# A change to a kernel

A Trainium2 kernel in raw Bass. Each change is traced through the code before it is run; then its result is given, and at the end why.

## The inputs

From the reference program:

~~~python
kernel_name = 'mk_decoder_postln_d1_seqx_r4_bd1d26'
~~~

The reference program's inputs, by name, type and shape:

~~~text
x: float32 [16, 256, 256]
ctx_1024: float32 [16, 256, 256]
L0_attn_wq: float32 [256, 256]
L0_attn_bq: float32 [256]
L0_attn_wk: float32 [256, 256]
L0_attn_bk: float32 [256]
L0_attn_wv: float32 [256, 256]
L0_attn_bv: float32 [256]
L0_attn_wo: float32 [256, 256]
L0_attn_bo: float32 [256]
L0_attn_w1: float32 [16, 256]
L0_attn_b1: float32 [256]
L0_attn_w2: float32 [256, 16]
L0_attn_b2: float32 [16]
L0_attn_hadamard: float32 [8, 8]
L0_attn_rot: float32 [16, 8, 3]
L0_xattn_wq1: float32 [16, 16, 16]
L0_xattn_wk1: float32 [16, 16, 16]
L0_xattn_wq2: float32 [16, 16, 16]
L0_xattn_wk2: float32 [16, 16, 16]
L0_xattn_wv: float32 [16, 16, 16]
L0_xattn_wo: float32 [256, 256]
L0_xattn_gain: float32 []
L0_ffn_router_w: float32 [256, 4]
L0_ffn_router_b: float32 [4]
L0_ffn_load_balancer: float32 [4]
L0_ffn_sw_w1: float32 [256, 1024]
L0_ffn_sw_w3: float32 [256, 1024]
L0_ffn_sw_w2: float32 [1024, 256]
L0_ffn_me_eq_w: float32 [256, 256]
L0_ffn_me_eq_b: float32 [256]
L0_ffn_me_wv: float32 [256, 256]
L0_ffn_me_bv: float32 [256]
L0_ffn_me_wo: float32 [256, 256]
L0_ffn_me_bo: float32 [256]
L0_ffn_me_c1w: float32 [256, 512]
L0_ffn_me_c1b: float32 [512]
L0_ffn_me_c2w: float32 [512, 256]
L0_ffn_me_c2b: float32 [256]
L0_ffn_ce_syn_w: float32 [256, 256]
L0_ffn_ce_syn_b: float32 [256]
L0_ffn_ce_wv: float32 [256, 256]
L0_ffn_ce_bv: float32 [256]
L0_ffn_ce_wo: float32 [256, 256]
L0_ffn_ce_bo: float32 [256]
L0_ffn_ce_n1g: float32 [256]
L0_ffn_ce_n1b: float32 [256]
L0_ffn_ce_f1w: float32 [256, 512]
L0_ffn_ce_f1b: float32 [512]
L0_ffn_ce_f2w: float32 [512, 256]
L0_ffn_ce_f2b: float32 [256]
L0_ffn_ce_n2g: float32 [256]
L0_ffn_ce_n2b: float32 [256]
L0_ffn_ce_gen_w: float32 [256, 256]
L0_ffn_ce_gen_b: float32 [256]
L0_ffn_ml_w1: float32 [256, 1024]
L0_ffn_ml_b1: float32 [1024]
L0_ffn_ml_w2: float32 [1024, 256]
L0_ffn_ml_b2: float32 [256]
~~~

## The kernel

This version passes the check below. Parts that the changes do not touch are left out, as marked.

~~~python
from contextlib import ExitStack
from concourse import mybir
F32 = mybir.dt.float32
F32R = mybir.dt.float32r
ALU = mybir.AluOpType
ACT = mybir.ActivationFunctionType
AX = mybir.AxisListType
NP = 8
TOK = 512
EPS = 1e-5
SPARE = 163840
TWO_PI = 6.283185307179586
CONST = {}
def const_columns():
    at = 0
    for name, n in (("ident", 128), ("sre", 32), ("sim", 32), ("hones", 16), ("hmask", 32), ("lomask", 1), ("second", 1), ("others", 1),
# ... lines 17 to 25 left out
    def wait_ge(self, sem, count):
        if count > self.at.get(sem.name, 0):
            self.e.wait_ge(sem, count)
            self.at[sem.name] = count
# ... lines 30 to 33 left out
    def done(self, ins):
        ins.then_inc(self.sem, 1)
        self.counts[self.sem.name] = self.counts.get(self.sem.name, 0) + 1
    def wait(self):
        self.w.wait_ge(self.sem, self.counts.get(self.sem.name, 0))
class Serial:
    counts = {}
    last = []
    def __init__(self, w):
        self.w = w
    def wait(self):
        if self.last:
            self.w.wait_ge(*self.last[0])
    def done(self, ins, sem):
        ins.then_inc(sem, 1)
        self.counts[sem.name] = self.counts.get(sem.name, 0) + 1
        self.last[:] = [(sem, self.counts[sem.name])]
# ... lines 51 to 66 left out
def f32(ap):
    return ap.bitcast(F32)
def mm(e, o, l, r, start, stop):
    return e.matmul(o, l, r, start=start, stop=stop, skip_group_check=True)
def mm3(e, o, lh, ll, rh, rl, first, last):
    mm(e, o, lh, rh, first, False)
    mm(e, o, lh, rl, False, False)
    return mm(e, o, ll, rh, False, last)
def dma(e, o, i, sem):
    e.dma_start(o, i).then_inc(sem, 16)
class Mem:
    def __init__(self, nc, ctx, a, out):
        self.nc, self.ctx, self.a, self.out = nc, ctx, a, out
        self.PP = [ctx.enter_context(nc.psum_tensor(f"ps{i}", [128, 2, 512], F32)) for i in range(4)]
        self.P = [self.PP[i // 2][:, i % 2, :] for i in range(8)]
        self.C = self.sbt(ctx, "C", [128, NCONST])
        self.X1 = self.sbt(ctx, "X1", [128, 32, 256])
        self.nhalf = self.sbt(ctx, "nhalf", [128, 16])
# ... lines 85 to 92 left out
        Serial.last.clear()
# ... lines 94 to 112 left out
    if J not in SOON_STEPS:
        return ()
    return range(SOON_STEPS.get(J - 1, FIRST_STEP - 1) + 1, SOON_STEPS[J] + 1)
def phase_a(M):
    nc, a, P, PP, X1, C, ident, nhalf = M.nc, M.a, M.P, M.PP, M.X1, M.C, M.ident, M.nhalf
    NIT = 2 * NP
    NJ = 4 * NIT
# ... lines 120 to 123 left out
    QS0 = put("QS", [128, 2, 3, TOK], F32R)
    QS1 = Place(M, SPARE)("QS1", [128, 2, 3, TOK], F32R)
    ST = {i: put(f"ST{i}", [128, 8, TOK], F32R) for i in (1, 2, 0)}
# ... lines 127 to 130 left out
    wvo = put("wvo", [128, 2, 2, 256])
# ... lines 132 to 145 left out
    BO = put("BO", [128, 256])
# ... lines 147 to 161 left out
    AG = put("AG", [128, 4, 2])
    RS = put("RS", [128, 4])
# ... lines 164 to 169 left out
    d_wts = M.sem("a_wts")
    d_bo = M.sem("a_bo")
    d_xm = M.sem("a_xm")
    d_st = [[M.sem(f"a_st{i}_{c}") for c in range(2)] for i in range(3)]
    d_s0 = [M.sem(f"a_s0_{k}") for k in range(4)]
# ... lines 175 to 193 left out
    dve_init = M.sem("a_dve_init")
    dve_x = M.sem("a_dve_x")
    dve_xs = M.sem("a_dve_xs")
    dve_qs = M.sem("a_dve_qs")
# ... lines 198 to 211 left out
    pool_hi = M.sem("a_pool_hi")
    pool_rs = M.sem("a_pool_rs")
# ... lines 214 to 221 left out
    def tile(n):
        return QS1 if n == 1 else QS0
# ... lines 224 to 238 left out
    def means2_due(J):
        return due(J, 10, 16, NP // 2)
    def stacked(w, n, c):
        if n:
            w.wait_ge(d_st[n % 3][c], 128 * (n // 3 + (n % 3 > 0)))
# ... lines 244 to 254 stand in the diff
            w.wait_ge(dve_x, 2 * p)
            w.wait_ge(dve_xs, p)
            dma(e, XT[:, :, :], xT[:, :, p * TOK:(p + 1) * TOK], d_xt)
        def stack(n, c):
            i = n % 3
            w.wait_ge(dve_qs, 4 * n + 2 * c + 2)
            w.wait_ge(pe_w1, 16 * (n - 2))
            w.wait_ge(pool_hi, 2 * n + c + 1)
            for h in range(8):
                dma(e, f32(ST[i][64 * c:64 * c + 48, h, :]), f32(tile(n)[16 * h:16 * h + 16, c, :, :]), d_st[i][c])
        dma(e, rot[:, :], a["rotP"], d_rot)
        dma(e, raw[:, 1, :, :], a["wk"].rearrange("(c p) n -> p c n", c=2), d_wk)
        load_x(0)
        for o, i in ((bqk[:, :, :], a["bqkv"]), (w1r[:, :], a["w1s"]), (b1c[:, :], a["b1c"]), (w2T[:, :, :], a["w2T"]),
                     (hri[:, :, :], a["hri"]), (b2c[:, :], a["b2c"])):
            dma(e, o, i, d_wts)
        dma(e, raw[:, 0, :, :], a["wq"].rearrange("(c p) n -> p c n", c=2), d_wq)
# ... lines 272 to 284 stand in the diff
            p = exp_due(J)
            if p is not None:
                w.wait_ge(act_tx, p + 1)
                w.wait_ge(pe_att, p - 1)
                for b in range(2):
                    r = 64 * (p % 2) + 32 * b
                    dma(e, TA[r:r + 16, :].rearrange("s (g t) -> s g t", g=4), TX[64 * b:64 * b + 64, :], d_ta)
# ... lines 292 to 295 left out
            if p is not None:
                w.wait_ge(dve_sm, p + 1)
                w.wait_ge(dve_tx, p)
                for b in range(2):
                    dma(e, WS[64 * b:64 * b + 64, :, :], SM[32 * b:32 * b + 16, :, :, :].rearrange("s g m t -> s g (m t)"), d_ws)
            p = due(J, 11, 8, NP)
            if p is not None:
                w.wait_ge(dve_x1, 2 * p)
                w.wait_ge(dve_wqk, 2)
                dma(e, XM[:, :, :], x_tm[:, 4 * p:4 * p + 4, :], d_xm)
# ... lines 306 to 311 stand in the diff
                first(EARLY_LOADS.index(J))
            for s in soon(J):
                step(s)
    def tensor(e, first, step):
        w = Passed(e)
# ... lines 317 to 319 left out
        def project(n, c, b, free):
# ... lines 321 to 324 left out
            for k in range(2):
                t = mm3(e, P[b][:, :], wqk[:, k1, 0, k, 128 * c:128 * c + 128], wqk[:, k1, 1, k, 128 * c:128 * c + 128],
                        XH[p % 2][:, k, 0, :], XH[p % 2][:, k, 1, :], k == 0, k == 1)
            t.then_inc(pe_proj, 1)
            return dve_qs, 4 * n + 2 * c + 2
        def means(m, free):
            w.wait_ge(d_wts, 128)
            w.wait_ge(dve_xs, 2 * m + 2)
            w.wait_ge(*free)
            for c in range(2):
                for k in range(2):
                    t = mm(e, P[6][:, 4 * c:4 * c + 4], wvo[:, 0, k, 128 * c:128 * c + 128], XS[:, k, :], c == 0 and k == 0, k == 1)
            t.then_inc(pe_mv, 1)
            return dve_mm, 2 * m + 1
        def means2(m, free):
            w.wait_ge(dve_mm, 2 * m + 2)
            w.wait_ge(*free)
            for k in range(2):
                for b in range(4):
                    t = mm(e, P[6][32 * b:32 * b + 32, 0:256], MM[:, k, b, :], wvo[:, 1, k, :], k == 0, k == 1)
            t.then_inc(pe_mb, 1)
            return dve_mb, m + 1
        def w1(s):
# ... lines 348 to 353 left out
            else:
                w.wait_ge(d_s0[q // 2], 64)
            w.wait_ge(act_th, s - 2)
            for c in range(2):
                t = mm(e, P[2 * b + c][:, :], w1s[64 * c:64 * c + 48, 128 * half:128 * half + 128], ST[n % 3][64 * c:64 * c + 48, q, :], True, True)
# ... lines 359 to 424 left out
        w.wait_ge(d_wts, 96)
# ... lines 426 to 433 left out
        for J in PERIODS:
# ... lines 435 to 483 left out
            u = last_due(J)
            if u is not None:
                free[7] = attend_last(u, free[7])
    def scalar(e, first, step_b):
        w = Passed(e)
# ... lines 489 to 495 stand in the diff
            w.wait_ge(pe_w1, s + 1)
            w.wait_ge(pe_w2, s // 4 - 1)
            e.activation(H1[s % 8][:, :, :], PP[s % 3][:, :, :], ACT.Tanh, bias=b1c[:, half:half + 1], scale=1.0).then_inc(act_th, 1)
        def square(n):
            w.wait_ge(pe_qe, n + 1)
            w.wait_ge(pe_qq, n)
            e.activation(SQ[:, :], P[7][:, :], ACT.Square, bias=0.0, scale=1.0).then_inc(act_sq, 1)
        for J in PERIODS:
# ... lines 504 to 527 left out
    def vector(e, first, step):
        w = Passed(e)
        seq = Chain(w, dve_seq)
        def split_x(p, k):
# ... lines 532 to 538 left out
            else:
# ... lines 540 to 542 left out
                e.tensor_reduce(XS[:, :, q:q + 2], XT[:, :, :].rearrange("q c (b t) -> q c b t", b=2), AX.X, ALU.add).then_inc(dve_xs, 1)
        def attended(p, u, b):
            w.wait_ge(pe_att, p + 1 + (u if p == NP - 1 else 0))
            w.wait_ge(d_xm, 16 * (p + 1))
            x1 = X1[:, 4 * p + 2 * u:4 * p + 2 * u + 2, :]
            e.tensor_tensor(x1, P[b][:, :].rearrange("q (v n) -> q v n", v=2), XM[:, 2 * u:2 * u + 2, :], ALU.add).then_inc(dve_x1, 1)
        def project(n, c, b):
            bias = bqk[:, 1 - n % 2, c:c + 1]
            w.wait_ge(d_wts, 96)
            w.wait_ge(pe_proj, 2 * n + c + 1)
            QS = tile(n)
            if n > 1:
                stacked(w, n - 1 if n > 2 else 0, c)
            e.tensor_scalar(QS[:, c, 0, :], P[b][:, :], bias, None, ALU.add).then_inc(dve_qs, 1)
            w.wait_ge(dve_qs, 4 * n + 2 * c + 1)
            e.scalar_tensor_tensor(out=QS[:, c, 1, :], in0=P[b][:, :], scalar=bias, in1=f32(QS[:, c, 0, :]),
                                   op0=ALU.add, op1=ALU.subtract).then_inc(dve_qs, 1)
        def angles():
            w.wait_ge(d_rot, 16)
            e.tensor_scalar(ang[:, 0, :], rot[:, :], 0.5, TWO_PI / 4, ALU.mult, ALU.add)
            seq.done(e.tensor_scalar(ang[:, 1, :], rot[:, :], 0.5, None, ALU.mult))
            seq.wait()
            seq.done(e.tensor_scalar(neg[:, :, :], ang[:, :, :], 1.0 / TWO_PI, None, ALU.mult))
# ... lines 566 to 570 left out
            seq.done(e.scalar_tensor_tensor(out=ang[:, :, :], in0=angf[:, :, :], scalar=-TWO_PI, in1=ang[:, :, :], op0=ALU.mult, op1=ALU.add))
            for sign, op in ((-1.0, ALU.is_gt), (1.0, ALU.is_lt)):
                seq.wait()
                seq.done(e.tensor_scalar(neg[:, :, :], ang[:, :, :], -sign * TWO_PI / 2, sign * TWO_PI, op, ALU.mult))
                seq.wait()
                seq.done(e.tensor_tensor(ang[:, :, :], ang[:, :, :], neg[:, :, :], ALU.add))
# ... lines 577 to 593 left out
        seq.done(e.tensor_scalar(lom[:, :], M.const("lomask"), -1.0, None, ALU.mult))
        seq.wait()
        e.scalar_tensor_tensor(out=w1s[:, :], in0=f32(w1h[:, :]), scalar=lom[:, 0:1], in1=w1r[:, :], op0=ALU.mult, op1=ALU.add).then_inc(dve_w1s, 1)
# ... lines 597 to 603 left out
        e.memset(TA[:, :], 1.0).then_inc(dve_init, 1)
        e.memset(MM[:, :, :, :], 0.0).then_inc(dve_init, 1)
        e.memset(BO[:, :], 0.0).then_inc(dve_init, 1)
        w.wait_ge(act_trig, 1)
        for k, name in ((0, "sre"), (1, "sim")):
            t = e.tensor_tensor(cs[:, k, :, :], M.const(name).unsqueeze(1).to_broadcast([128, 16, 32]),
                                trg[:, k, :].unsqueeze(2).to_broadcast([128, 16, 32]), ALU.mult)
# ... lines 611 to 617 left out
        def products(n):
# ... lines 619 to 621 left out
            e.tensor_scalar(SM[:, :, 0, :], low.rearrange("q (g t) -> q g t", g=4), KM[:, 0:1], None, ALU.mult)
            e.tensor_scalar(SM[:, :, 1, :], low.rearrange("q (g t) -> q g t", g=4), KM[:, 1:2], None, ALU.mult).then_inc(dve_sm, 1)
        for J in PERIODS:
            j = J - 2
            if 0 <= j <= NJ - 2:
                w.wait_ge(pe_w2, j + 1)
                w.wait_ge(pe_qe, j // 4)
                e.tensor_scalar(EE[:, j % 4, :], P[6][:, :], b2p[:, 0:1], None, ALU.add).then_inc(dve_ee, 1)
# ... lines 630 to 634 left out
            if m is not None:
                w.wait_ge(pe_mv, m + 1)
                e.tensor_scalar(MV[:, 0, :], P[6][:, 0:4], 1.0 / 256, bqk[:, 2, 0:1], ALU.mult, ALU.add)
                e.tensor_scalar(MV[:, 1, :], P[6][:, 4:8], 1.0 / 256, bqk[:, 2, 1:2], ALU.mult, ALU.add).then_inc(dve_mm, 1)
                w.wait_ge(dve_mm, 2 * m + 1)
                w.wait_ge(pe_mb, m)
                w.wait_ge(dve_init, 3)
                e.tensor_tensor(MM[:, :, :, 0:16], M.const("hmask").rearrange("q (c h) -> q c h", c=2).unsqueeze(2).to_broadcast([128, 2, 4, 16]),
                                MV[:, :, :].unsqueeze(3).to_broadcast([128, 2, 4, 16]), ALU.mult).then_inc(dve_mm, 1)
# ... lines 644 to 650 left out
            if m is not None:
                w.wait_ge(pe_mb, m + 1)
                w.wait_ge(pe_att, 2 * m)
                w.wait_ge(d_bo, 64)
                e.tensor_tensor(MB[:, :], P[6][:, 0:256], BO[:, :], ALU.add).then_inc(dve_mb, 1)
# ... lines 656 to 668 left out
            if p is not None:
# ... lines 670 to 673 left out
                seq.done(e.tensor_tensor(RC[:, :, :], RC[:, :, :], WS[:, :, :], ALU.mult))
# ... lines 675 to 684 left out
            if p is not None:
                w.wait_ge(dve_x1, 2 * p + 2)
                for v in range(4):
                    t = e.bn_stats(BN[:, v, :], X1[:, 4 * p + v, :])
# ... lines 689 to 692 left out
                for v in range(4):
                    t = e.bn_aggr(AG[:, v, :], BN[:, v, :])
                t.then_inc(dve_ag, 1)
            p = due(J, 25, 8, POOL_NORM)
            if p is not None:
                w.wait_ge(pool_rs, p + 1)
                for v in range(4):
                    t = e.tensor_scalar(X1[:, 4 * p + v, :], X1[:, 4 * p + v, :], AG[:, v, 0:1], RS[:, v:v + 1], ALU.subtract, ALU.mult)
                t.then_inc(dve_nrm, 1)
    def gpsimd(e, first, step):
        w = Passed(e)
        one = Serial(w)
        one.done(e.memset(zero[:, :], 0.0), pool_zero)
        one.done(e.memset(nhalf[:, :], -0.5), pool_seq)
        def again(n, c):
            w.wait_ge(dve_qs, 4 * n + 2 * c + 1)
# ... lines 709 to 711 left out
            one.done(e.tensor_copy(tile(n)[:, c, 2, :], f32(tile(n)[:, c, 0, :])), pool_hi)
# ... lines 713 to 715 left out
        for J in PERIODS:
# ... lines 717 to 737 left out
    ends = {"xs": (dve_xs, NP), "stack": [(d_st[0][c], 128 * 5) for c in range(2)], "nrm": normalised, "w1": pe_w1, "w2": (pe_w2, NJ),
# ... lines 739 to 746 left out
def phase_b(M, a_end):
    nc, a, P, PP, X1, ident, nhalf = M.nc, M.a, M.P, M.PP, M.X1, M.ident, M.nhalf
# ... lines 749 to 755 left out
    wo = put("wob", [128, 2, 2, 256], F32R)
# ... lines 757 to 788 left out
    AG = put("AGb", [128, 4, 2])
    RS = put("RSb", [128, 4])
# ... lines 791 to 829 left out
    act_g = M.sem("b_act_g")
# ... lines 831 to 997 left out
    def tensor(e):
# ... lines 999 to 1009 left out
        def prep_k(B, m):
# ... lines 1011 to 1014 left out
            mm3(e, P[7], G[:, m, c, 0, :], G[:, m, c, 1, :], CH[p % 2][:, c, 0, :], CH[p % 2][:, c, 1, :], True, True).then_inc(pe_k, 1)
# ... lines 1016 to 1178 left out
    def scalar(e):
# ... lines 1180 to 1182 left out
        def first():
# ... lines 1184 to 1187 left out
            t.then_inc(act_g, 1)
# ... lines 1189 to 1238 left out
    def vector(e):
# ... lines 1240 to 1244 left out
        def first():
            after(w, "stack")
            w.wait_ge(act_g, 1)
# ... lines 1248 to 1251 left out
            seq.done(e.tensor_scalar(ngain[:, :], M.gcol[:, :], -1.0, None, ALU.mult))
            seq.wait()
            e.scalar_tensor_tensor(out=gains[:, :], in0=M.const("second"), scalar=ngain[:, 0:1], in1=M.const("others"),
                                   op0=ALU.mult, op1=ALU.add).then_inc(dve_gain, 1)
            w.wait_ge(d_w, 32)
            w4 = bd[:, 4, :, :].rearrange("p c (h e) -> p (c h) e", e=16)
            seq.done(e.tensor_reduce(VM[:, :], w4, AX.X, ALU.add))
            seq.wait()
            seq.done(e.tensor_scalar(VM[:, :], VM[:, :], 1.0 / 16, None, ALU.mult))
# ... lines 1261 to 1266 left out
        def step(s):
            o = out_due(s - 1)
            if o is not None:
# ... lines 1270 to 1273 left out
                x2 = X1[:, tile:tile + n, :]
                e.tensor_tensor(x2, x2, P[6][:, 0:256 * n].rearrange("p (v f) -> p v f", v=n), ALU.add).then_inc(dve_x2, n)
            o = turn_o_due(s - 1)
            if o is not None:
# ... lines 1278 to 1283 left out
                e.tensor_tensor(PR[:, :, 8 * f:8 * f + 8, :], v7[:, :, :, 0:16],
                                ZR[:, :, :, :].rearrange("p q h m -> p q (h m)").unsqueeze(3).to_broadcast([128, 2, 8, 16]), ALU.mult).then_inc(dve_pr, 1)
# ... lines 1286 to 1299 left out
            if u is not None:
                w.wait_ge(act_oq, u + 1)
                w.wait_ge(pool_on, u)
                e.tensor_reduce(VR[:, :], OQ[:, :, :], AX.X, ALU.add).then_inc(dve_vr, 1)
# ... lines 1304 to 1308 left out
            if s == -45:
                after_stack(w, 13)
                e.tensor_copy(wo[:, :, 0, :], wor[:, :, :]).then_inc(dve_w, 1)
                w.wait_ge(dve_w, 3)
                e.tensor_tensor(wo[:, :, 1, :], wor[:, :, :], f32(wo[:, :, 0, :]), ALU.subtract).then_inc(dve_w, 1)
# ... lines 1314 to 1321 left out
            for v in range(4):
                p = due(s, 57 + 2 * v, 32, NP)
                if p is not None:
                    w.wait_ge(dve_x2, 4 * p + 4)
                    seq.done(e.bn_stats(BN[:, v, :], X1[:, 4 * p + v, :]))
            p = due(s, 65, 32, NP)
            if p is not None:
                seq.wait()
                w.wait_ge(pool_nrm, p)
                for v in range(4):
                    t = e.bn_aggr(AG[:, v, :], BN[:, v, :])
                t.then_inc(dve_ag, 1)
            f = fold_due(s - 1)
            if f is not None:
# ... lines 1336 to 1351 left out
                elif f < 12 and PRODUCTS[f // 2]:
# ... lines 1353 to 1355 left out
                    if f < 2:
                        seq.done(t)
                        seq.wait()
                        t = e.tensor_tensor(RI[:, c, 128 * c:128 * c + 128], RI[:, c, 128 * c:128 * c + 128], ident, ALU.add)
                elif f == 8:
                    t = e.tensor_tensor(BC[:, 0, :], BC[:, 0, :], o[:, 0:256], ALU.add)
                elif f == 9:
                    t = e.tensor_tensor(br[:, 1, :], br[:, 1, :], o[:, 0:256], ALU.add)
                elif f == 12:
                    t = e.tensor_copy(BS, o)
                else:
                    c8 = cols[:, 0:8].rearrange("p (x c) -> p c x", x=2)
                    t = e.tensor_tensor(c8, c8, o[:, 0:8].rearrange("p (c x) -> p c x", x=2), ALU.add)
                t.then_inc(dve_fold, 1)
        return first, step
    def gpsimd(e):
        w = Passed(e)
        one = Serial(w)
# ... lines 1374 to 1394 left out
        def step(s):
# ... lines 1396 to 1425 left out
            if u is not None:
                w.wait_ge(dve_pr, 2 * u + 2)
                one.wait()
                one.done(e.tensor_tensor(OC[:, :, :, :].rearrange("p q h e -> p (q h) e"), PR[:, :, 0::2, :].rearrange("p q h e -> p (q h) e"),
                                         PR[:, :, 1::2, :].rearrange("p q h e -> p (q h) e"), ALU.add), pool_oc)
            u = due(s, 15, 8, NU)
            if u is not None:
                w.wait_ge(dve_vr, u + 1)
                one.wait()
                one.done(e.tensor_scalar(VR[:, :], VR[:, :], EPS, None, ALU.add), pool_seq)
                one.wait()
                one.done(e.tensor_tensor(VR[:, :], VR[:, :], nhalf[:, 0:16], ALU.pow), pool_seq)
                w.wait_ge(pe_n, u)
                one.wait()
                one.done(e.tensor_tensor(ON[:, :, :].rearrange("p q (h e) -> p (q h) e", e=16), OC[:, :, :, :].rearrange("p q h e -> p (q h) e"),
                                         VR[:, :].unsqueeze(2).to_broadcast([128, 16, 16]), ALU.mult), pool_on)
            p = due(s, 66, 32, NP)
            if p is not None:
                w.wait_ge(dve_ag, p + 1)
                one.wait()
                one.done(e.tensor_scalar(RS[:, :], AG[:, :, 1], EPS, None, ALU.add), pool_seq)
                one.wait()
                one.done(e.tensor_tensor(RS[:, :], RS[:, :], nhalf[:, 0:4], ALU.pow), pool_seq)
            for v in range(4):
                p = due(s, 68 + 2 * v, 32, NP)
                if p is not None:
                    one.wait()
                    one.done(e.tensor_scalar(X1[:, 4 * p + v, :], X1[:, 4 * p + v, :], AG[:, v, 0:1], RS[:, v:v + 1], ALU.subtract, ALU.mult),
# ... lines 1454 to 1456 left out
    ends = {"gathered": [(d_ld[i % 2][i // 2], 64 * NP) for i in range(8)], "values": pe_pv, "scores": pe_st, "projected": (pe_v, 4 * NP),
            "turned": (pe_o, 2 * NU), "small": (d_V, 96), "folds": dve_fold, "normalised": pool_nrm, "output": (pe_out, 4 * NP)}
    return sync, tensor, scalar, vector, gpsimd, ends
# ... lines 1460 to 1463 left out
LOADS = {238: (("sw_w1", 0), ("sw_w3", 0)), 243: (("sw_w2", 0), ("sw_w1", 1)), 258: (("sw_w3", 1), ("sw_w2", 1)),
         259: (("ce_f1w", 0), ("ce_f2w", 0), ("me_c2w", 0)), 278: (("ml_w1", 0), ("ce_gen_w", 0)), 279: (("ml_w1", 1), ("ml_w2", 0), ("ml_w2", 1))}
POOL_TAKES = {243: ("sw_w1", 0), 245: ("sw_w3", 0)}
DVE_TAKES = {250: ("sw_w2", 0), 255: ("sw_w1", 1)}
CHUNK_TAKES = {1: ("sw_w3", 1), 3: ("sw_w2", 1), 5: ("ce_f1w", 0), 6: ("ce_f2w", 0), 8: ("me_c2w", 0), 9: ("ml_w1", 0), 11: ("ml_w1", 1),
# ... lines 1469 to 1477 stand in the diff
def chunk(i):
    return ("sw", i) if i < 8 else ("ce", i - 8) if i < 12 else ("me", i - 12) if i < 16 else ("ml", i - 16)
def first_bank(i):
    return 2 * i % 4 if i < 8 else i % 4
def second_added(j):
# ... lines 1483 to 1487 left out
def phase_c(M, b_end):
    nc, a, P, X1, ident, nhalf = M.nc, M.a, M.P, M.X1, M.ident, M.nhalf
    W = {}
# ... lines 1491 to 1504 left out
    AG = put("AGc", [128, 4, 2])
# ... lines 1506 to 1515 left out
    PB = put("PB", [128, 4, 4])
    RS = put("RSc", [128, 4])
# ... lines 1518 to 1524 left out
    out_tm = M.out.rearrange("(n p) f -> p n f", p=128)
    d_tc = M.sem("c_tc")
    d_g = {step: M.sem(f"c_g{step}") for step in LOADS}
    d_out = M.sem("c_out")
# ... lines 1529 to 1536 left out
    pe_last = M.sem("c_pe_last")
# ... lines 1538 to 1540 left out
    act_g = M.sem("c_act_g")
# ... lines 1542 to 1557 left out
    dve_add = M.sem("c_dve_add")
# ... lines 1559 to 1561 left out
    pool_rs = M.sem("c_pool_rs")
# ... lines 1563 to 1580 left out
    def sync(e):
        w = Passed(e)
        def ask(name, q, sem):
# ... lines 1584 to 1589 left out
            dma(e, RAW[name, q][:, :, :], i, sem)
        def early(s):
            if s == 238:
                for end in gathered:
                    w.wait_ge(*end)
                for o, i in ((BC[:, 1:3, :], a["BC"][:, 1:3, :]), (bf, a["BC"][:, 3, :]), (RB[:, :, :], a["RB"]), (gc[:, :, :], a["gc"])):
                    dma(e, o, i, d_tc)
# ... lines 1597 to 1606 left out
                w.wait_ge(*b_end["output"])
                w.wait_ge(dve_br, 1)
            for way in LOADS.get(s, ()):
                ask(*way, d_g[s])
        def rest():
# ... lines 1612 to 1622 stand in the diff
        free = M.free
        free[0] = free[1] = (b_end["folds"], 12)
        def load_x(j):
            w.wait_ge(b_end["normalised"], j + 1)
            for c, b in enumerate(in_bank(j)):
                if j:
                    w.wait_ge(*free[b])
                for i in range(4):
                    t = e.transpose(P[b][:, 128 * i:128 * i + 128], X1[:, 4 * j + i, 128 * c:128 * c + 128], ident)
                t.then_inc(pe_x, 1)
                free[b] = (dve_x, 2 * j + c + 1)
        def synergy(j):
            w.wait_ge(dve_x, 2 * j + 2)
            split(w, "ce", 0)
            wt = W["ce", 0]
            for i, b in enumerate(syn_banks(j)):
                if b > 3:
                    w.wait_ge(*free[b])
                else:
                    w.wait_ge(act_g, 24 * (j - 1) + b + 21)
                for k in range(2):
                    t = mm3(e, P[b][:, 0:260], XH[:, k, 0, 128 * i:128 * i + 128], XH[:, k, 1, 128 * i:128 * i + 128],
                            wt[:, 0, k, :], wt[:, 1, k, :], k == 0, k == 1)
# ... lines 1646 to 1663 left out
        def generate(j):
            w.wait_ge(dve_gt, 2 * j + 2)
            split(w, "ce_gen_w", 0)
            wt = W["ce_gen_w", 0]
            for i, b in enumerate(GEN_BANKS):
                if b > 3:
                    w.wait_ge(*free[b])
                else:
                    w.wait_ge(act_g, 24 * j + b + 21)
                o = P[b][:, 0:256]
                for k in range(2):
                    t = mm3(e, o, NTh[:, k, 128 * i:128 * i + 128], NTl[:, k, 128 * i:128 * i + 128],
                            wt[:, 0, k, :], wt[:, 1, k, :], k == 0, k == 1)
                t.then_inc(pe_gen, 1)
                free[b] = (dve_add, ADDS * j + 21 + i)
        def layer(name, hc, hi, lo, b):
            q = 0 if name in ("ce_f1w", "me") else hc // 4
            split(w, name, q)
            wt, at = W[name, q], 128 * (hc % 4)
            for k in range(2):
                t = mm3(e, P[b], wt[:, 0, k, at:at + 128], wt[:, 1, k, at:at + 128], hi[:, k, :], lo[:, k, :], k == 0, k == 1)
            return t
        def first(j, i):
            x, hc = chunk(i)
            b = first_bank(i)
            hi, lo = XH[:, :, 0, :], XH[:, :, 1, :]
            if x == "sw":
                if hc > 1:
                    w.wait_ge(act_g, 24 * j + hc - 1)
                else:
                    w.wait_ge(*free[b])
                layer("sw_w1", hc, hi, lo, b).then_inc(pe_a, 1)
                if hc > 1:
                    w.wait_ge(dve_b, 8 * j + hc - 1)
                else:
                    w.wait_ge(*free[b + 1])
                layer("sw_w3", hc, hi, lo, b + 1).then_inc(pe_b, 1)
                return
            if x == "ce":
                w.wait_ge(dve_nt, 2 * j + 2)
                if hc % 2:
                    w.wait_ge(dve_b, 8 * j + 7 + hc // 2)
                else:
                    w.wait_ge(act_g, 24 * j + 7 + hc // 2)
            else:
                w.wait_ge(act_g, 24 * j + i - 3)
            if x == "ce":
                t = layer("ce_f1w", hc, NTh, NTl, b)
            else:
                t = layer("me" if x == "me" else "ml_w1", hc, hi, lo, b)
            t.then_inc(pe_a, 1)
        def second(n, tiles=range(4), done=pe_second):
            j, i = n // 24, n % 24
            x, hc = chunk(i)
            name, last = {"sw": ("sw_w2", 7), "ce": ("ce_f2w", 3), "me": ("me_c2w", 3), "ml": ("ml_w2", 7)}[x]
            g = GH[n % 4]
            w.wait_ge(dve_h, 2 * n + 2)
            split(w, name, hc // 4)
            wt = W[name, hc // 4]
            w.wait_ge(b_end["folds"], 14)
            for v in tiles:
                u = v // 2
                o = P[4 + u][:, 256 * (v % 2):256 * (v % 2) + 256]
                if hc == 0 and v % 2 == 0:
                    if x == "me":
# ... lines 1729 to 1736 stand in the diff
            first(j, i)
            if i == 5:
                turn_n(j)
            if i == 20:
                gen_turn(j)
            if i == 22:
                generate(j)
            if i >= LAG:
                if i < 23 or j + 1 < NP:
                    second(24 * j + i - LAG)
            elif i and j:
                second(24 * j + i - LAG)
            if i == 23 and j + 1 < NP:
                load_x(j + 1)
                second(24 * j + 21)
        def early(s):
# ... lines 1753 to 1756 left out
            if s in EARLY:
                work(0, EARLY[s])
        def rest():
            for j in range(NP):
                if j:
# ... lines 1762 to 1770 stand in the diff
        def load_x(j):
            w.wait_ge(b_end["scores"], 240)
            w.wait_ge(pe_a, 24 * j)
            for c, b in enumerate(in_bank(j)):
                w.wait_ge(pe_x, 2 * j + c + 1)
# ... lines 1776 to 1787 left out
        def work(j, i):
            n = 24 * j + i
            x, hc = chunk(i)
# ... lines 1791 to 1794 left out
            if x == "sw":
                e.activation(g[:, :], o, ACT.Silu, bias=0.0, scale=1.0).then_inc(act_g, 1)
            else:
                w.wait_ge(b_end["folds"], 14)
                col = {"ce": 4, "me": 0, "ml": 8}[x] + hc
                f = ACT.Relu if x == "ce" else ACT.Gelu
                e.activation(g[:, :], o, f, bias=cols[:, col:col + 1], scale=1.0).then_inc(act_g, 1)
# ... lines 1802 to 1819 left out
        def early(s):
            if s == INPUT + 1:
                load_x(0)
            if s in EARLY:
                work(0, EARLY[s])
        def rest():
            for j in range(NP):
                for i in range(0 if j else len(EARLY), 24):
                    work(j, i)
        return early, rest
    def vector(e):
        w = Passed(e)
        seq = Chain(w, dve_seq)
        def load_x(j):
            for c, b in enumerate(in_bank(j)):
                w.wait_ge(act_x, 2 * j + c + 1)
                e.tensor_tensor(XH[:, c, 1, :], P[b], f32(XH[:, c, 0, :]), ALU.subtract).then_inc(dve_x, 1)
        def take(name, q):
# ... lines 1838 to 1844 left out
            if name in ("ce_f1w", "ce_gen_w"):
                v = 0 if name == "ce_f1w" else 1
                for k in range(2):
                    t = e.scalar_tensor_tensor(out=lo[:, k, :], in0=raw[:, k, :], scalar=gc[:, v, k:k + 1], in1=f32(hi[:, k, :]),
                                               op0=ALU.mult, op1=ALU.subtract)
# ... lines 1850 to 1852 left out
        def rows():
            w.wait_ge(d_tc, 64)
            e.tensor_tensor(RB[:, 0, :], RB[:, 0, :], RB[:, 1, :], ALU.add)
            e.tensor_tensor(BC[:, 2, :], BC[:, 2, :], bf, ALU.add).then_inc(dve_rb, 1)
# ... lines 1857 to 1860 left out
        def synergy(j):
# ... lines 1862 to 1865 left out
            for i, b in enumerate(syn_banks(j)):
                w.wait_ge(pe_syn, 4 * j + i + 1)
                e.tensor_tensor(NN[:, i, :], P[b][:, 0:256], BC[:, 0, :], ALU.add)
                e.tensor_tensor(LG[:, i, :], P[b][:, 256:260], RB[:, 0, :], ALU.add).then_inc(dve_syn, 1)
        def stats(q, X):
# ... lines 1871 to 1876 left out
            for v in range(4):
                t = e.bn_aggr(AG[:, v, :], BN[:, v, :])
            t.then_inc(dve_ag, 1)
        def center(q, X):
            w.wait_ge(pool_rs, q + 1)
            for v in range(4):
                t = e.tensor_scalar(X[:, v, :], X[:, v, :], AG[:, v, 0:1], RS[:, v:v + 1], ALU.subtract, ALU.mult)
            t.then_inc(dve_ctr, 1)
        def route(j):
# ... lines 1886 to 1896 left out
            e.tensor_tensor(ge, ge, u4, ALU.mult)
            seq.done(e.tensor_tensor(gt, gt, d4, ALU.mult))
            seq.wait()
            seq.done(e.tensor_tensor(ge, ge, gt, ALU.add))
            seq.wait()
            seq.done(e.tensor_reduce(SL[:, :, :].rearrange("p t i -> p (t i)"), GE[:, :, :, :].rearrange("p t i j -> p (t i) j"), AX.X, ALU.add))
            seq.wait()
            seq.done(e.tensor_scalar(SL[:, :, :], SL[:, :, :], 1.5, None, ALU.is_ge))
        def route2(j):
            seq.wait()
            seq.done(e.tensor_tensor(LS[:, :, :], SL[:, :, :], LG[:, :, :], ALU.mult))
            seq.wait()
            seq.done(e.tensor_reduce(SS[:, :], LS[:, :, :], AX.X, ALU.add))
            seq.wait()
            seq.done(e.tensor_scalar(LS[:, :, :], LG[:, :, :], 2.0, None, ALU.mult))
            seq.wait()
            e.tensor_tensor(LS[:, :, :], LS[:, :, :], SS[:, :].unsqueeze(2).to_broadcast([128, 4, 4]), ALU.subtract).then_inc(dve_ls, 1)
        def route3(j):
            w.wait_ge(act_ls, j + 1)
            seq.done(e.tensor_scalar(LS[:, :, :], LS[:, :, :], 0.5, 0.5, ALU.mult, ALU.add))
            seq.wait()
            w.wait_ge(dve_add, ADDS * j)
            e.tensor_tensor(PB[:, :, :], LS[:, :, :], SL[:, :, :], ALU.mult).then_inc(dve_pb, 1)
# ... lines 1920 to 1923 left out
        def add_expert(j, k, n, count):
            w.wait_ge(pe_second, n + 1)
            w.wait_ge(dve_pb, j + 1)
            w.wait_ge(dve_add, count)
            for v in range(4):
                o = P[4 + v // 2][:, 256 * (v % 2):256 * (v % 2) + 256]
                e.scalar_tensor_tensor(out=X1[:, 4 * j + v, :], in0=o, scalar=PB[:, v, k:k + 1], in1=X1[:, 4 * j + v, :],
                                       op0=ALU.mult, op1=ALU.add).then_inc(dve_add, 1)
        def add_bias(j, k):
            w.wait_ge(dve_br, 1)
            w.wait_ge(dve_add, ADDS * j + 4 * k + (0 if j else 4))
            for v in range(4):
                e.scalar_tensor_tensor(out=X1[:, 4 * j + v, :], in0=BR[:, k - 1, :], scalar=PB[:, v, k:k + 1], in1=X1[:, 4 * j + v, :],
                                       op0=ALU.mult, op1=ALU.add).then_inc(dve_add, 1)
        def generate(j):
            w.wait_ge(dve_add, ADDS * j + 20)
            for v, b in enumerate(GEN_BANKS):
                w.wait_ge(pe_gen, 4 * j + v + 1)
                e.scalar_tensor_tensor(out=X1[:, 4 * j + v, :], in0=P[b][:, 0:256], scalar=PB[:, v, 2:3], in1=X1[:, 4 * j + v, :],
                                       op0=ALU.mult, op1=ALU.add).then_inc(dve_add, 1)
        def scaled(j):
# ... lines 1945 to 1947 left out
            seq.done(e.tensor_tensor(RR[:, :, :], NN[:, :, :], BC[:, 1, :].unsqueeze(1).to_broadcast([128, 4, 256]), ALU.mult))
        def shifted(j):
            seq.wait()
            e.tensor_tensor(RR[:, :, :], RR[:, :, :], BC[:, 2, :].unsqueeze(1).to_broadcast([128, 4, 256]), ALU.add).then_inc(dve_rr, 1)
        def ff_add(j):
            w.wait_ge(pe_second, 24 * j + 12)
            w.wait_ge(dve_rr, j + 1)
            for u in range(2):
                e.tensor_tensor(RR[:, 2 * u:2 * u + 2, :], P[4 + u].rearrange("p (v n) -> p v n", v=2), RR[:, 2 * u:2 * u + 2, :],
                                ALU.add).then_inc(dve_ff, 1)
        def work(j, i):
            n = 24 * j + i
            x, hc = chunk(i)
            g, h = GF[n % 2], GH[n % 4]
            w.wait_ge(act_g, n + 1)
            if x == "sw":
                w.wait_ge(pe_b, 8 * j + hc + 1)
                e.tensor_tensor(g[:, :], g[:, :], P[first_bank(i) + 1], ALU.mult).then_inc(dve_b, 1)
                w.wait_ge(dve_b, 8 * j + hc + 1)
# ... lines 1967 to 1971 left out
            if i == 2 and j:
                add_expert(j - 1, 3, 24 * j - 1, ADDS * j - 4)
# ... lines 1974 to 1992 left out
            if i == 3 and j:
                w.wait_ge(dve_add, ADDS * j)
                stats(out_stats(j - 1), X1[:, 4 * j - 4:4 * j, :])
            if i == 4 and j:
                center(out_stats(j - 1), X1[:, 4 * j - 4:4 * j, :])
# ... lines 1998 to 2008 left out
            if i == 10:
                add_expert(j, 0, 24 * j + 7, ADDS * j)
# ... lines 2011 to 2014 left out
            if i == 18:
                add_expert(j, 1, 24 * j + 15, ADDS * j + second_added(j))
        def early(s):
# ... lines 2018 to 2025 left out
            if s in EARLY:
                work(0, EARLY[s])
        def rest():
            for j in range(NP):
                if j:
                    synergy(j)
# ... lines 2032 to 2056 stand in the diff
    def gpsimd(e):
        w = Passed(e)
        one = Serial(w)
        def take(name, q):
            hi, lo, raw = W[name, q][:, 0, :, :], W[name, q][:, 1, :, :], RAW[name, q][:, :, :]
# ... lines 2062 to 2066 left out
        def root(q):
# ... lines 2068 to 2070 left out
            one.done(e.tensor_scalar(RS[:, :], AG[:, :, 1], EPS, None, ALU.add), pool_seq)
            one.wait()
            one.done(e.tensor_tensor(RS[:, :], RS[:, :], nhalf[:, 0:4], ALU.pow), pool_rs)
# ... lines 2074 to 2080 left out
        def early(s):
            if s in POOL_TAKES:
                take(*POOL_TAKES[s])
            if s in EARLY:
                work(0, EARLY[s])
        def rest():
# ... lines 2087 to 2100 stand in the diff
    with ExitStack() as ctx:
        M = Mem(nc, ctx, a, out)
        sync_a, tensor_a, scalar_a, vector_a, gpsimd_a, end_a = phase_a(M)
        sync_b, tensor_b, scalar_b, vector_b, gpsimd_b, end_b = phase_b(M, end_a)
        sync_c, tensor_c, scalar_c, vector_c, gpsimd_c = phase_c(M, end_b)
# ... lines 2106 to 2152 left out
def layout(inputs):
# ... lines 2154 to 2184 left out
    second = ((p % 64 >= 32) & (p % 32 < 16))[:, None]
    put("second", second.astype(f))
    put("others", (~second).astype(f))
    r = {"consts": c, "x": x, "xT": x.T, "gain": np.broadcast_to(X["gain"].reshape(1, 1), (128, 1))}
    for k in ("wq", "wk", "wv", "wo"):
# ... lines 2190 to 2211 left out
    r["bo"] = A["bo"].reshape(1, 256)
    bd = np.zeros((128, 5, 2, 128), f)
    for k, name in enumerate(("wq1", "wk1", "wq2", "wk2", "wv")):
        for c in range(2):
            for h in range(8):
                w = X[name][8 * c + h]
                bd[16 * h:16 * h + 16, k, c, 16 * h:16 * h + 16] = w.T if name == "wv" else w
    r["bdw"] = bd
    r["xwoT"] = X["wo"].T
# ... lines 2221 to 2251 left out
~~~

## The check

Each version is built for the chip and then run in the instruction-level simulator with its race detector on. The run must end, and the outputs must be finite and agree with the reference within bounds. A version can fail by a data race, a semaphore race, a deadlock, NaN or inf, wrong values, a read of memory that it has not written, or a refusal by the build. The simulator fills memory that was never written with NaN and refuses most reads of bytes that still belong to an earlier tile. The race detector takes semaphore waits and drains, with what follows from them, as order. Queue order serves between TensorE's matmuls and transposes, except in the row-tile case below; on another engine it does not order a compute instruction's write after an earlier compute instruction's read, whatever the distance. It also counts as data races, when nothing orders them, two engines on one PSUM bank and 32-partition quadrant, reads included; two matmuls from different row tiles of one tiling mode into one bank and quadrant; and two Pool instructions in which different Q7 cores both read or both write the same 16 partitions, the cores being counted from each operand's start partition. A wait on an engine's compute instruction covers its earlier compute instructions. Most reads of SBUF or PSUM bytes last written under another tensor's name are refused, padding included.

## Change 1, to the kernel above

~~~diff
--- before.py
+++ after.py
@@ -244,11 +244,6 @@
         else:
             for k in range(4):
                 w.wait_ge(d_s0[k], 64)
-    def first_stack(e, w, c, heads):
-        w.wait_ge(dve_qs, 2 * c + 2)
-        w.wait_ge(pool_hi, c + 1)
-        for h in heads:
-            dma(e, f32(ST[0][64 * c:64 * c + 48, h, :]), f32(QS0[16 * h:16 * h + 16, c, :, :]), d_s0[h // 2])
     def sync(e, first, step):
         w = Passed(e)
         def load_x(p):
@@ -272,13 +267,12 @@
         dma(e, C[:, :], a["consts"], M.d_const)
         dma(e, M.gcol[:, :], a["gain"], M.d_const)
         load_x(1)
-        for c, heads in ((0, (0, 1, 2)), (1, (0, 2)), (0, (3, 4, 5)), (1, (4, 5)), (0, (6, 7)), (1, (6, 7))):
-            first_stack(e, w, c, heads)
-        for o, i in ((wvo[:, 0, :, :], a["wv"].rearrange("(c p) n -> p c n", c=2)), (wvo[:, 1, :, :], a["wo"].rearrange("(c p) n -> p c n", c=2))):
-            dma(e, o, i, d_wts)
-        w.wait_ge(dve_init, 3)
-        for b in range(4):
-            dma(e, BO[32 * b + 16:32 * b + 17, :], a["bo"], d_bo)
+        for k in range(4):
+            for c in range(2):
+                w.wait_ge(dve_qs, 2 * c + 2)
+                w.wait_ge(pool_hi, c + 1)
+                for h in (2 * k, 2 * k + 1):
+                    dma(e, f32(ST[0][64 * c:64 * c + 48, h, :]), f32(QS0[16 * h:16 * h + 16, c, :, :]), d_s0[k])
         for c in range(2):
             stack(1, c)
         for J in PERIODS:
@@ -306,6 +300,12 @@
             pr = project_due(J)
             if pr is not None:
                 stack(*pr)
+            if J == 4:
+                for o, i in ((wvo[:, 0, :, :], a["wv"].rearrange("(c p) n -> p c n", c=2)), (wvo[:, 1, :, :], a["wo"].rearrange("(c p) n -> p c n", c=2))):
+                    dma(e, o, i, d_wts)
+                w.wait_ge(dve_init, 3)
+                for b in range(4):
+                    dma(e, BO[32 * b + 16:32 * b + 17, :], a["bo"], d_bo)
             if J in EARLY_LOADS:
                 for c in range(2):
                     stacked(w, 1, c)
@@ -489,7 +489,6 @@
         w.wait_ge(dve_ang, 1)
         e.activation(trg[:, :, :], ang[:, :, :], ACT.Sin, bias=0.0, scale=1.0).then_inc(act_trig, 1)
         e.activation(SQ[:, 0:1], ang[:, 0, 0:1], ACT.Tanh, bias=0.0, scale=1.0)
-        first_stack(e, w, 1, (1, 3))
         def step(s):
             half = s % 4 // 2
             w.wait_ge(d_wts, 96)
@@ -1469,9 +1468,11 @@
                12: ("ml_w2", 0), 13: ("ml_w2", 1), 15: ("ce_gen_w", 0)}
 ORDER = [*DVE_TAKES.values(), *CHUNK_TAKES.values()]
 INPUT, ROWS, SYNERGY = 250, 254, 257
-EARLY = {259: 0, 262: 1, 264: 2, 266: 3, 268: 4, 270: 5, 274: 6, 278: 7, 282: 8, 288: 9, 294: 10}
+EARLY = {259: 0, 262: 1, 264: 2, 266: 3, 268: 4, 272: 5, 274: 6, 278: 7, 282: 8, 288: 9, 294: 10}
 GEN_BANKS = (7, 6, 0, 1)
 LAG = 3
+LAST = ((0, 1), (2,), (3,))
+APART = 24 * NP - 4
 ADDS = 28
 FIRST_BIASES = {19: (1,), 21: (2, 3)}
 BIASES = {11: (1,), 12: (2,), 13: (3,)}
@@ -1612,11 +1613,11 @@
             for j in range(NP - 1):
                 w.wait_ge(dve_ctr, out_stats(j) + 1)
                 dma(e, out_tm[:, 4 * j:4 * j + 4, :], X1[:, 4 * j:4 * j + 4, :], d_out)
-            for u in range(2):
-                t = 4 * NP - 4 + 2 * u
+            for u, tiles in enumerate(LAST):
+                t = 4 * NP - 4 + tiles[0]
                 w.wait_ge(dve_ctr, 3 * NP + u)
-                dma(e, out_tm[:, t:t + 2, :], X1[:, t:t + 2, :], d_out)
-            w.wait_ge(d_out, 16 * (NP + 1))
+                dma(e, out_tm[:, t:t + len(tiles), :], X1[:, t:t + len(tiles), :], d_out)
+            w.wait_ge(d_out, 16 * (NP - 1 + len(LAST)))
         return early, rest
     def tensor(e):
         w = Passed(e)
@@ -1729,8 +1730,11 @@
                         w.wait_ge(dve_ff, 2 * j + u + 1)
                     else:
                         w.wait_ge(dve_add, ADDS * j + 2 * u + {"sw": -2, "ce": 2, "ml": second_added(j) + 2}[x])
-                t = mm3(e, o, g[:, 0, 128 * v:128 * v + 128], g[:, 1, 128 * v:128 * v + 128], wt[:, 0, hc % 4, :], wt[:, 1, hc % 4, :],
-                        hc == 0 and v % 2 == 0, hc == last)
+                begins, ends = hc == 0 and v % 2 == 0, hc == last or (n == APART - 1 and v == 3)
+                if done is pe_last and v == 3:
+                    w.wait_ge(act_g, 24 * NP - 1)
+                    o, begins = P[2][:, 0:256], n == APART
+                t = mm3(e, o, g[:, 0, 128 * v:128 * v + 128], g[:, 1, 128 * v:128 * v + 128], wt[:, 0, hc % 4, :], wt[:, 1, hc % 4, :], begins, ends)
             if done is pe_second or hc == last:
                 t.then_inc(done, 1)
         def work(j, i):
@@ -1762,9 +1766,9 @@
                     synergy(j)
                 for i in range(0 if j else len(EARLY), 24):
                     work(j, i)
-            for u in range(2):
-                for n in range(24 * NP - 4, 24 * NP):
-                    second(n, (2 * u, 2 * u + 1), pe_last)
+            for tiles in LAST:
+                for n in range(APART, 24 * NP):
+                    second(n, tiles, pe_last)
         return early, rest
     def scalar(e):
         w = Passed(e)
@@ -2032,25 +2036,28 @@
                 for i in range(0 if j else len(EARLY), 24):
                     work(j, i)
             x1 = X1[:, 4 * NP - 4:4 * NP, :]
-            for u in range(2):
+            def add_last(v, o):
+                e.scalar_tensor_tensor(out=x1[:, v, :], in0=o, scalar=PB[:, v, 3:4], in1=x1[:, v, :],
+                                       op0=ALU.mult, op1=ALU.add).then_inc(dve_add, 1)
+            for u, tiles in enumerate(LAST):
                 w.wait_ge(pe_last, u + 1)
-                w.wait_ge(dve_add, ADDS * NP - 4)
-                for v in (2 * u, 2 * u + 1):
-                    o = P[4 + u][:, 256 * (v % 2):256 * (v % 2) + 256]
-                    e.scalar_tensor_tensor(out=x1[:, v, :], in0=o, scalar=PB[:, v, 3:4], in1=x1[:, v, :],
-                                           op0=ALU.mult, op1=ALU.add).then_inc(dve_add, 1)
-                w.wait_ge(dve_add, ADDS * NP - 2 + 2 * u)
+                w.wait_ge(dve_add, ADDS * NP - 4 if u < 2 else ADDS * NP)
+                for v in tiles:
+                    add_last(v, P[2][:, 0:256] if v == 3 else P[4 + v // 2][:, 256 * (v % 2):256 * (v % 2) + 256])
+                w.wait_ge(dve_add, ADDS * NP + (-2, -1, 1)[u])
                 w.wait_ge(dve_ctr, 3 * NP - 1)
-                for v in (2 * u, 2 * u + 1):
+                for v in tiles:
                     t = e.bn_stats(BN[:, v, :], x1[:, v, :])
                 seq.done(t)
                 seq.wait()
-                for v in (2 * u, 2 * u + 1):
+                for v in tiles:
                     t = e.bn_aggr(AG[:, v, :], BN[:, v, :])
                 t.then_inc(dve_ag, 1)
-            for u in range(2):
+                if u == 1:
+                    add_last(3, P[5][:, 256:512])
+            for u, tiles in enumerate(LAST):
                 w.wait_ge(pool_rs, 3 * NP + u)
-                for v in (2 * u, 2 * u + 1):
+                for v in tiles:
                     t = e.tensor_scalar(x1[:, v, :], x1[:, v, :], AG[:, v, 0:1], RS[:, v:v + 1], ALU.subtract, ALU.mult)
                 t.then_inc(dve_ctr, 1)
         return early, rest
@@ -2087,14 +2094,15 @@
             for j in range(NP):
                 for i in range(0 if j else len(EARLY), 24):
                     work(j, i)
-            for u in range(2):
+            for u, tiles in enumerate(LAST):
                 w.wait_ge(dve_ag, 3 * NP + u)
                 w.wait_ge(dve_ctr, 3 * NP - 1)
-                rs, ag = RS[:, 2 * u:2 * u + 2], AG[:, 2 * u:2 * u + 2, 1]
+                n = len(tiles)
+                rs, ag = RS[:, tiles[0]:tiles[0] + n], AG[:, tiles[0]:tiles[0] + n, 1]
                 one.wait()
                 one.done(e.tensor_scalar(rs, ag, EPS, None, ALU.add), pool_seq)
                 one.wait()
-                one.done(e.tensor_tensor(rs, rs, nhalf[:, 0:2], ALU.pow), pool_rs)
+                one.done(e.tensor_tensor(rs, rs, nhalf[:, 0:n], ALU.pow), pool_rs)
         return early, rest
     return sync, tensor, scalar, vector, gpsimd
 def build_program(nc, a, out):
~~~

### Trace

1. The hunks in order.
 - `first_stack` is deleted. Sync now issues all 16 copies QS0→ST[0] itself, on `d_s0[k]`. The `wvo` (`d_wts`) and `BO` (`d_bo`) loads leave the preamble and move into period J == 4.
 - Scalar loses its `first_stack(e, w, 1, (1, 3))`.
 - `EARLY` moves chunk 5 from step 270 to 272. `LAST = ((0, 1), (2,), (3,))` and `APART = 188` are new.
 - Sync output goes from two stores to three on `d_out`.
 - `second` sends v = 3 of n = 188..191 to bank 2 instead of the second half of bank 5.
 - The tensor tail loops over `LAST`.
 - The vector tail has three groups plus an extra add, on `dve_add`, `dve_ag` and `dve_ctr`.
 - The Pool tail has three roots on `pool_rs`, with widths 2, 1, 1.

2. First stack. Does each `d_s0[k]` still reach 64? For k = 0, c = 0 and 1 with h = 0 and 1 give four DMAs of 16, so 64; k = 3 covers h = 6, 7 the same way. The old split also used `d_s0[h // 2]`, with heads 1 and 3 of c = 1 coming from scalar. All 16 pairs (c, h) occur once. Each source is guarded by `w.wait_ge(dve_qs, 2 * c + 2)` and `w.wait_ge(pool_hi, c + 1)`: both DVE planes and the Pool copy of that c. QS0 is overwritten by `project(2, ...)` only after `stacked(w, 0, c)`, whose printed branch waits for all four `d_s0[k]` at 64. Closed.

3. Can the new order hang? Sync now needs `dve_qs` 4 before its second copy group. Both x tiles, the weights, `C` and `gcol` are already issued by then, so the producers of `dve_qs` 4 need nothing queued behind on sync. On scalar, the deleted block held waits on `dve_qs` and `pool_hi`. Did later ACT work lean on them? `step` carries its own `pe_w1` and `d_wts` waits, and `square` waits for `pe_qe` before writing `SQ`. The Tanh that touched `SQ[:, 0:1]` precedes the H1 activations, and their `act_th` leads through PE to `pe_qe`, so that write pair is still ordered. Closed.

4. Moved loads. `d_wts` gets six loads (96) in the preamble and two more at J == 4 (128). Could a wvo increment satisfy a wait for 96 early? The wvo loads follow sync's wait on `dve_qs` 2, and DVE's `project` waits `d_wts` 96 before its first `dve_qs`. So 96 is complete before the seventh load is issued, and 128 means all eight. `means` waits 128 before reading `wvo[:, 0]`. `means2` follows through `dve_mm`, which follows `pe_mv`. `BO` is read under `d_bo` 64, and its load still waits `dve_init` 3, after the memset.

5. Does J == 4 come too late, forming a cycle with `means`? Ahead of it in sync lies `stack(*pr)`, for n = 3 at that point if any; `pe_w1, 16 * (n - 2)` is 16 there. `means2_due` starts from offset 10. The line that places `means` is left out. Its consumers sit close before means2, and a PE stop at `means` for `d_wts` 128 would wait for sync, whose inputs at J ≤ 4 include early projections, `pe_w1` 16 and `dve_init`. The printed lines show no cycle.

6. `EARLY`. Chunk 5 moves on tensor, scalar, vector and Pool together, since each tests `s in EARLY`. The order 268 → 272 → 274 stays ascending, so chunk counts such as `act_g`, `dve_h` and `pe_a` keep their sequence. `first_bank(5)` = 2, so banks 2 and 3, guarded by `act_g` and `dve_b` as hc = 5 > 1. Phase B lines at steps 270–272 are left out; the printed lines give no reversed dependence.

7. `second` for the tail. n = 188 is chunk 20, ml, hc = 4. `work(7, 22)` issues n = 187, and i = 23 is skipped for j = 7, so the tail owns exactly 188..191. `GH[n % 4]` holds these four in four slots. For n = 187, v = 3, `ends` is True on the bank 5 half; v = 2 then continues there with start False. Does that stop harm v = 2? The Trainium skill's PSUM page states that `last_mm` behaves as 0x0, so the written bits stay and v = 2 keeps adding.

8. Bank 2. For v = 3 `begins` is `n == APART`, so n = 188 clears and overwrites columns 0:256, and 189..191 accumulate; the stop falls at hc = 7. Who last used bank 2? Chunk 22 (n = 190) by `i % 4`, read by ACT, giving `act_g` 191. The new `w.wait_ge(act_g, 24 * NP - 1)` is 191. Chunk 23 uses bank 3, and `GEN_BANKS` are 7, 6, 0, 1. Closed. All four n are also past `dve_h` 2n + 2, up to 384, which implies those activations, so the wait cannot hang.

9. Bank sharing while DVE reads. u = 0: DVE reads bank 4 after `pe_last` 1, PE writes bank 5. u = 1: DVE reads bank 5 after `pe_last` 2, PE writes bank 2. The extra `add_last(3, P[5][:, 256:512])` also reads bank 5 after `pe_last` 2, when PE has no more bank 5 writes. u = 2 reads bank 2 after `pe_last` 3. `pe_last` rises once per `LAST` entry, since hc == 7 is true only for n = 191. No collision.

10. `dve_add` with ADDS * NP = 224. Start 220. u = 0: v0, v1 give 222, wait 224 − 2 = 222. u = 1: v2 gives 223, wait 223, then the extra add gives 224. u = 2: wait 224 before reading `x1[:, 3]` again, add gives 225, wait 225 before `bn_stats`. Does splitting v = 3 alter its value? The parts from 184..187 and 188..191 are each scaled by `PB[:, 3, 3]` and added, which is the same sum up to rounding.

11. Statistics. The passing code's first tail waits, `dve_ag` 24 and `pool_rs` 24, put both counts at 23 beforehand. New counts are 24, 25, 26 for `dve_ag`, `pool_rs` and `dve_ctr`, matching `3 * NP + u` everywhere. `bn_aggr` follows `seq.wait()`. AG and RS columns are 0:2, 2:3 and 3:4, disjoint, so DVE writing AG column 3 does not touch what Pool reads. The old readers are covered by `dve_ctr` 23. The final `tensor_scalar` waits `pool_rs`, which follows `dve_ag`, which covers `bn_stats`.

12. Pool operands for n = 1: `RS[:, 2:3]`, `AG[:, 2:3, 1]` and `nhalf[:, 0:1]` are all [128, 1] in SBUF, serialised by `one.wait()`. Legal.

13. Output. t = 28, 30, 31 with lengths 2, 1, 1 covers 28..31. The final wait is 16 * (7 + 3) = 160, for seven plus three DMAs. Correct.

14. Weighing: no fault was followed to a failure. The riskiest new access is the PE write into bank 2, closed by the `act_g` 191 wait; next is the second add on `x1[:, 3]`, closed by the 224 wait. What remains is the unseen phase B interleaving around step 272 and the unseen period of `means`. The forecast is a pass.

Verdict before the run: it passes the check (chance of passing: 88 in 100).

### Result

The version passed the check.

## Why change 1 passed

A near version failed with a data race:

~~~text
PsumBankConflict: PSUM bank conflict (core 0): DVE READ(ps2) and the earlier PE WRITE(ps2) both use PSUM bank 5, partitions 0-31, and nothing orders them: the earlier instruction is PE instruction #9438 and engine DVE is only synchronized with PE instructions through #9426.
Prior Instruction I-21040 :  PE Matmult out=[dt.float32@ps2_set+768:[[1024, 128], [1, 256]]] in=[dt.float32r@W_ml_w21_set+768:[[2048, 128], [1, 256]], dt.float32r@GH3_set+896:[[1024, 128], [1, 128]]] start_tensor_calc=False stop_tensor_calc=True tile_size=(128, 128) tile_position=(0, 0)  update:S[c_pe_last]++1
[cut]
~~~

From that version to this one (the hunks that bear on the fault; one other is left out):

~~~diff
--- before.py
+++ after.py
@@ -1473,4 +1473,5 @@
 LAG = 3
 LAST = ((0, 1), (2,), (3,))
+APART = 24 * NP - 4
 ADDS = 28
 FIRST_BIASES = {19: (1,), 21: (2, 3)}
@@ -1730,6 +1731,9 @@
                     else:
                         w.wait_ge(dve_add, ADDS * j + 2 * u + {"sw": -2, "ce": 2, "ml": second_added(j) + 2}[x])
-                t = mm3(e, o, g[:, 0, 128 * v:128 * v + 128], g[:, 1, 128 * v:128 * v + 128], wt[:, 0, hc % 4, :], wt[:, 1, hc % 4, :],
-                        hc == 0 and v % 2 == 0, hc == last)
+                begins, ends = hc == 0 and v % 2 == 0, hc == last or (n == APART - 1 and v == 3)
+                if done is pe_last and v == 3:
+                    w.wait_ge(act_g, 24 * NP - 1)
+                    o, begins = P[2][:, 0:256], n == APART
+                t = mm3(e, o, g[:, 0, 128 * v:128 * v + 128], g[:, 1, 128 * v:128 * v + 128], wt[:, 0, hc % 4, :], wt[:, 1, hc % 4, :], begins, ends)
             if done is pe_second or hc == last:
                 t.then_inc(done, 1)
@@ -2033,12 +2037,13 @@
                     work(j, i)
             x1 = X1[:, 4 * NP - 4:4 * NP, :]
+            def add_last(v, o):
+                e.scalar_tensor_tensor(out=x1[:, v, :], in0=o, scalar=PB[:, v, 3:4], in1=x1[:, v, :],
+                                       op0=ALU.mult, op1=ALU.add).then_inc(dve_add, 1)
             for u, tiles in enumerate(LAST):
                 w.wait_ge(pe_last, u + 1)
-                w.wait_ge(dve_add, ADDS * NP - 4)
+                w.wait_ge(dve_add, ADDS * NP - 4 if u < 2 else ADDS * NP)
                 for v in tiles:
-                    o = P[4 + v // 2][:, 256 * (v % 2):256 * (v % 2) + 256]
-                    e.scalar_tensor_tensor(out=x1[:, v, :], in0=o, scalar=PB[:, v, 3:4], in1=x1[:, v, :],
-                                           op0=ALU.mult, op1=ALU.add).then_inc(dve_add, 1)
-                w.wait_ge(dve_add, ADDS * NP - 4 + tiles[-1] + 1)
+                    add_last(v, P[2][:, 0:256] if v == 3 else P[4 + v // 2][:, 256 * (v % 2):256 * (v % 2) + 256])
+                w.wait_ge(dve_add, ADDS * NP + (-2, -1, 1)[u])
                 w.wait_ge(dve_ctr, 3 * NP - 1)
                 for v in tiles:
@@ -2049,4 +2054,6 @@
                     t = e.bn_aggr(AG[:, v, :], BN[:, v, :])
                 t.then_inc(dve_ag, 1)
+                if u == 1:
+                    add_last(3, P[5][:, 256:512])
             for u, tiles in enumerate(LAST):
                 w.wait_ge(pool_rs, 3 * NP + u)
~~~

The place most easily broken is the last expert's split into `LAST` groups. Tiles 2 and 3 share bank 5, and DVE starts tile 2 after `pe_last` 2 while PE goes on with tile 3.

The near version kept tile 3 in bank 5. Its message names the PE write at `ps2_set+768`, the second half of that bank, as #9438, with DVE ordered only through #9426. The distance is 12, which is four chunks of three matmuls, so #9426 is likely the end of the tile 2 group and the DVE read likely tile 2's add; the read itself is cut from the message.

Here `o, begins = P[2][:, 0:256], n == APART` sends the last four chunks of tile 3 to bank 2, so PE writes nothing in bank 5 after `pe_last` 2. `w.wait_ge(act_g, 24 * NP - 1)`, that is 191, covers ACT's read of chunk 22 there. The earlier part of tile 3 stays in bank 5 and is added by `add_last(3, P[5][:, 256:512])`; the wait for `ADDS * NP`, 224, orders the two adds.

The deciding rule, two engines on one bank and quadrant with nothing ordering them, is in the check and the message. The Trainium skill's PSUM page calls it a hardware error on trn2, even at disjoint columns. Not run on a chip.

The trace in hindsight. The forecast was right. Step 9 decided it, with steps 7, 8 and 10 closing the bits, bank 2's last reader and the order of the adds. Recounted: `ADDS * NP` is 224, the `dve_add` waits run 220, 222, 223, 224, 225, the tail's chunks are 188 to 191, and the output wait is 160.

Step 5 rested on left-out lines: the period of `means` and which n reaches `stack(*pr)` at J 4. Step 6 rested on unseen phase B lines. The pass settles both in the simulator: no deadlock from the loads moved to J 4 and no fault from moving chunk 5 to step 272.

To carry over. When a final accumulation is split so that one engine reads a tile while PE continues with the next, check whether the two tiles share a PSUM bank, not just columns. If one moves to another bank, check that bank's last reader and how the two partial sums are joined.
